# A change to a kernel

A Trainium2 kernel in raw Bass. Each change is traced through the code before it is run; then its result is given, and at the end why.

## The inputs

From the reference program:

~~~python
kernel_name = 'mk_cond_seq_d1_seqx_r4_0b3fc7'
_drawn_inputs = setup_inputs
def setup_inputs(seed: int=0):
    np.random.seed(seed)
    _w = jnp.asarray
    def _rec_inputs():
        import jax
        import jax.numpy as jnp
        _rk = jax.random.key(seed)
        x = -0.0003929 + 0.9999 * jax.random.normal(jax.random.fold_in(_rk, 1), (128, 64, 256), jnp.float32)
        _lenS = 64 - jax.random.randint(jax.random.fold_in(_rk, 7), (128,), 0, max(1, 64 // 4) + 1, jnp.int32)
        _lenS2 = 64 - jax.random.randint(jax.random.fold_in(_rk, 8), (128,), 0, max(1, 64 // 4) + 1, jnp.int32)
        cond_256 = -0.0209273 + 1.04763 * jax.random.normal(jax.random.fold_in(_rk, 11), (128, 64), jnp.float32)
        return (x, cond_256)
    x, cond_256 = _rec_inputs()
    def _L0_cond_setup():
        import jax, jax.numpy as jnp
        import numpy as np
        EPS = 1e-06
        def act_quant(x):
            scale = 127.0 / jnp.clip(jnp.max(jnp.abs(x), axis=-1, keepdims=True), 1e-05, None)
            return jnp.clip(jnp.round(x * scale), -128.0, 127.0) / scale
        def weight_quant(w):
            scale = 1.0 / jnp.clip(jnp.mean(jnp.abs(w)), 1e-05, None)
            return jnp.clip(jnp.round(w * scale), -1.0, 1.0) / scale
        key = jax.random.key(seed)
        k0, k1, k2, k3, k4 = jax.random.split(key, 5)
        B, S, D, FF, C = (4, 1024, 256, 1024, 64)
        return {'x': jax.random.normal(k0, (B, S, D), jnp.float32), 'cond': jax.random.normal(k1, (B, C), jnp.float32), 'norm_w': jax.random.normal(k2, (D, C), jnp.float32) * 0.02, 'up_w': jax.random.normal(k3, (2 * FF, D), jnp.float32) * 0.02, 'down_w': jax.random.normal(k4, (D, FF), jnp.float32) * 0.02}
    _L0_cond_all = _L0_cond_setup()
    _L0_cond_in = {k: v for k, v in _L0_cond_all.items() if k in ('norm_w', 'up_w', 'down_w')}
    del _L0_cond_all
    return {'x': x, 'cond_256': cond_256, 'L0_cond_norm_w': _L0_cond_in['norm_w'], 'L0_cond_up_w': _L0_cond_in['up_w'], 'L0_cond_down_w': _L0_cond_in['down_w']}
def setup_inputs(seed=0):
    import zlib
    import numpy as np
    out = dict(_drawn_inputs(seed))
    spreads = {}
    factors = {'cond_256': 8.0, 'L0_cond_norm_w': 8.0}
    for name, (base, spread) in spreads.items():
        noise = np.random.default_rng([zlib.crc32(name.encode()), seed]).standard_normal(out[name].shape)
        drawn = base * np.exp(spread * noise) if base else spread * noise
        out[name] = jnp.asarray(drawn.astype(out[name].dtype))
    for name, factor in factors.items():
        out[name] = (out[name] * factor).astype(out[name].dtype)
    return out
~~~

## The kernel

This version passes the check below. Parts that the changes do not touch are left out, as marked.

~~~python
import concourse.bass as bass
from concourse import mybir
from contextlib import ExitStack
def cond_bitlinear_ffn(nc: bass.Bass, x, cond_norm, up_wT, down_wT, out):
    fp32, fp16, bf16 = mybir.dt.float32, mybir.dt.float16, mybir.dt.bfloat16
    int16, int32 = mybir.dt.int16, mybir.dt.int32
    ALU, ACT, AX = mybir.AluOpType, mybir.ActivationFunctionType, mybir.AxisListType
    P = 128
    B, S, D = x.shape
    C = cond_norm.shape[0]
    FF = down_wT.shape[0]
    KD = D // P
    NF = FF // P
    NG = 4
    TOK = NG * P
    NT = B * S // TOK
    G = NT * NG
    BT = TOK // S
    SP_B = P // BT
    CW = 512
    NJ = FF // CW
    VAL, GATE = 0, 1
    AHEAD = 2
    F32G = 2
    XS, HS, QS, US, HA = 6, 3, 6, 3, 4
    DEQ, YS, LATE = 16, 4, 5
    W0, W1 = 12, 60
    NP = (W1 - W0) // 2
    NB = KD * 2
    EPS = 1e-6
    QMIN = 1e-5
    TINY = 1e-30
    TOP, H_ROOM = 2.0 ** 10, 2.0 ** -2
    EXP_BITS = 0x7F800000
    x_tiles = x.rearrange("b s d -> (b s) d").rearrange("(t p n) d -> t p (n d)", p=P, n=NG)
    out_tiles = out.rearrange("b s d -> (b s) d").rearrange("(t p n) d -> t p (n d)", p=P, n=NG)
    def quantised(g):
        return max(0, min(G, g - (2 if g < 20 else 1 if g < W1 + 2 else 0)))
    def downed(g):
        behind = 5 if g < 10 else 4 if g < 24 else 3 if g < G else 0
        return max(0, min(G, g - behind))
    def paired(g):
        return W0 <= g < W1
    def hcount(g):
        return g + 1 - F32G if g < W0 else W0 - F32G + g - W1 + 1
    def hgroup(i):
        return i + F32G if i < W0 - F32G else W1 + i - (W0 - F32G)
    def vals(g, j):
        if g < W0:
            return NJ * g + j + 1
        if g < W1:
            return NJ * W0 + g - W0 + 1
        return NJ * W0 + W1 - W0 + NJ * (g - W1) + j + 1
    def hs(g, j):
        if g < W0:
            return NJ * g + j + 1
        if g < W1:
            return NJ * W0 + 3 * ((g - W0) // 2) + (3 if j else 1 + (g - W0) % 2)
        return NJ * W0 + 3 * NP + NJ * (g - W1) + j + 1
    scale_dram = nc.dram_tensor("scale_dram", [B, D], fp32).ap()
    ctx = ExitStack()
    with ctx:
        def sb(name, shape, dt):
            return ctx.enter_context(nc.sbuf_tensor(name, shape, dt))
        def pb(name, shape, dt=fp32):
            return ctx.enter_context(nc.psum_tensor(name, shape, dt))
        def sem(name):
            return ctx.enter_context(nc.semaphore(name))
        ident = sb("ident", [P, P], fp32)
        ident_bf = sb("ident_bf", [P, P], bf16)
        ones = sb("ones", [P, P], fp32)
        half_neg = sb("half_neg", [P, NG], fp32)
        eps = sb("eps", [P, NG], fp32)
        table = sb("table", [P, 1], fp32)
        cn_sb = sb("cn_sb", [C, B + D], fp32)
        cond_sb, norm_sb = cn_sb[:, 0:B], cn_sb[:, B:B + D]
        scaleT = sb("scaleT", [P, KD, BT], fp32)
        hT32 = sb("hT32", [P, F32G, KD, P], fp32)
        cond_rep = sb("cond_rep", [C, BT, SP_B], fp32)
        scale_nat = sb("scale_nat", [P, D], fp32)
        scale_tok = sb("scale_tok", [P, 2, D], fp32)
        maxima = sb("maxima", [P, 1 + 2 * NJ], fp32)
        chunk_max = sb("chunk_max", [P, 2], fp32)
        top = sb("top", [4, NJ], fp32)
        top_low = sb("top_low", [4, NJ], fp32)
        top_pow = sb("top_pow", [4, NJ], fp32)
        top_diag = sb("top_diag", [4, NJ, 4], fp32)
        power = sb("power", [P, 1 + 2 * NJ], fp32)
        recip = sb("recip", [P, 1 + 2 * NJ], fp32)
        comp = sb("comp", [P, NJ, 2], fp32)
        w_in = sb("w_in", [P, NJ, 2, KD, CW], fp32)
        w_hi = sb("w_hi", [P, NJ, 2, KD, CW], fp16)
        w_lo = sb("w_lo", [P, NJ, 2, KD, CW], fp16)
        wt_raw = w_in[:, 0, :, :, :].rearrange("p s k c -> p (s k) c")
        wt_full = w_in[:, 1, :, :, :].rearrange("p s k c -> p (s k) c")
        dw = sb("dw", [P, NF, D], fp32)
        dw_abs = sb("dw_abs", [P, NF, D], bf16)
        dw_int = sb("dw_int", [P, NF, D], int16)
        dw_q = sb("dw_q", [P, NF, D], bf16)
        dsum = sb("dsum", [P, 1], fp32)
        dmean = sb("dmean", [P, 1], fp32)
        drec = sb("drec", [P, 1], fp32)
        dmean127 = sb("dmean127", [P, 1], fp32)
        x_sb = sb("x_sb", [P, XS, NG, D], fp32)
        squares_out = sb("squares_out", [P, 2, NG, D], bf16)
        msq = sb("msq", [P, 2, NG], fp32)
        msq_eps = sb("msq_eps", [P, 2, NG], fp32)
        rms = sb("rms", [P, 2, NG], fp32)
        rms_s = sb("rms_s", [P, 2, NG], fp32)
        h = sb("h", [P, 2, D], fp32)
        h_hl = sb("h_hl", [P, 2, 2, D], fp16)
        hp = sb("hp", [P, 2, 2, NB, P], fp32)
        hp_hl = sb("hp_hl", [P, 2, 2, 2, NB, P], fp16)
        hpT = sb("hpT", [P, 2, 2, 2, NB, P], fp16)
# ... lines 115 to 120 left out
        hT = sb("hT", [P, HS, 2, KD, P], fp16)
        gel = sb("gel", [P, US + 1, CW], fp32)
        act_h = sb("act_h", [P, HA, NJ, CW], fp32)
        tmax = sb("tmax", [P, 2], fp32)
# ... lines 125 to 133 left out
        y_out = sb("y_out", [P, 2, NG, D], fp32)
        ps_gate = [pb(f"ps_gate{i}", [P, CW]) for i in range(US)]
        ps_val = [pb(f"ps_val{i}", [P, CW]) for i in range(US)]
        ps_y = [pb(f"ps_y{i}", [P, CW]) for i in range(2)]
        ps_chainU, ps_one, ps_two = ps_gate[2], ps_gate[1], ps_val[2]
# ... lines 139 to 186 left out
        hmul_ready = sem("hmul_ready")
        h_ready = sem("h_ready")
        tmax_ready = sem("tmax_ready")
        tclip_ready = sem("tclip_ready")
# ... lines 191 to 205 left out
        gelu_ready = sem("gelu_ready")
# ... lines 207 to 216 left out
        gate_ready = sem("gate_ready")
        val_ready = sem("val_ready")
# ... lines 219 to 222 left out
            def load_w(j, s):
                sp.dma_start(w_in[:, j, s, :, :], up_wT[:, j, s, :, :]).then_inc(w_loaded[j][s], 16)
            def load_x(t):
                if t >= XS:
                    sp.wait_ge(y_summed, NG * (t - XS + 1))
                sp.dma_start(x_sb[:, t % XS, :, :].rearrange("p n d -> p (n d)"), x_tiles[t, :, :])\
                    .then_inc(x_loaded[t % XS], 16)
            def load_scale(t):
                if t == 1:
                    sp.wait_ge(scale_stored, 16)
                if t >= 2:
                    last = NG * (t - 1) - 1
                    if paired(last):
                        sp.wait_ge(pair_mul, last - W0 + 1)
                    else:
                        sp.wait_ge(hmul_ready, hcount(last))
                rows = scale_dram[BT * t:BT * (t + 1), :].unsqueeze(1).broadcast_to([BT, SP_B, D])
                sp.dma_start(scale_tok[:, t % 2, :], rows).then_inc(scale_loaded[t % 2], 16)
            def turn_h(g):
                i = hcount(g) - 1
                sp.wait_ge(lo_ready, hcount(g))
                if i >= HS:
                    sp.wait_ge(val_ready, vals(hgroup(i - HS), NJ - 1))
                sp.dma_start_transpose(out=hT[:, i % HS, :, :, :].rearrange("p s k t -> p (s k) t"),
                                       in_=h_hl[:, g % 2, :, :].rearrange("p s d -> p (s d)"))\
                    .then_inc(hT_loaded[i % HS], 16)
            def turn_pair(i, part):
                sp.wait_ge(pair_lo, 2 * i + part + 1)
                if i >= 2:
                    sp.wait_ge(two_ready, 2 * (i - 1))
                sp.dma_start_transpose(out=hpT[:, i % 2, part, :, :, :].rearrange("p s b t -> p (s b) t"),
                                       in_=hp_hl[:, i % 2, part, :, :, :].rearrange("p s b t -> p (s b t)"))\
                    .then_inc((own_loaded, sums_loaded)[part][i % 2], 16)
            def turn_q(g):
                sp.wait_ge(q_ready, g + 1)
                if g >= QS:
                    sp.wait_ge(y_ready, g - QS + 1)
                sp.dma_start_transpose(out=qT[:, g % QS, :, :], in_=q_bf[:, g % 2, :])\
                    .then_inc(qT_loaded[g % QS], 16)
            def store(t):
                sp.wait_ge(y_summed, NG * (t + 1))
                sp.dma_start(out_tiles[t, :, :], y_out[:, t % 2, :, :].rearrange("p n d -> p (n d)"))\
                    .then_inc(y_stored[t % 2], 16)
# ... lines 266 to 280 left out
            def loads(g):
                t, n = g // NG, g % NG
                if n == (0 if paired(g) else 2) and t + 2 < NT:
                    load_scale(t + 2)
                if g in (4, 6, 9):
                    load_x({4: 3, 6: 4, 9: 5}[g])
                done, before = downed(g - 2) // NG, downed(g - 3) // NG
                for i in range(before, min(done, NT - 1)):
                    store(i)
                    if i + XS < NT:
                        load_x(i + XS)
            def turn_quantised(g):
                for i in range(quantised(g - 1), min(quantised(g), G - 1)):
                    turn_q(i)
# ... lines 295 to 331 left out
        def _(pool):
            def rms_of(t, lo=0, hi=NG):
                i = t + 1 if t or lo else 0
                pool.wait_ge(msq_ready, i + 1)
                nc.gpsimd.tensor_tensor(msq_eps[:, t % 2, lo:hi], msq[:, t % 2, lo:hi], eps[:, lo:hi], ALU.add)\
                    .then_inc(rms_step, 1)
                pool.wait_ge(rms_step, i + 1)
                if t >= 2:
                    pool.wait_ge(rms_s_ready, t - 1)
                if t == 2:
                    pool.wait_ge(h_ready, NJ * F32G)
                nc.gpsimd.tensor_tensor(rms[:, t % 2, lo:hi], msq_eps[:, t % 2, lo:hi], half_neg[:, lo:hi], ALU.pow)\
                    .then_inc(rms_ready, 1)
            def low_part(g):
                pool.wait_ge(hi_ready, hcount(g))
                nc.gpsimd.tensor_tensor(h_hl[:, g % 2, 1, :], h[:, g % 2, :], h_hl[:, g % 2, 0, :], ALU.subtract)\
                    .then_inc(lo_ready, 1)
            def pair_sums(i):
                pool.wait_ge(pair_mul, 2 * i + 2)
                if i >= 2:
                    pool.wait_ge(pair_lo, 2 * (i - 1))
                own, sums = hp[:, i % 2, 0, :, :], hp[:, i % 2, 1, :, :]
                nc.gpsimd.tensor_tensor(sums[:, 0, :], own[:, 2, :], own[:, 3, :], ALU.add).then_inc(pair_sum, 1)
                nc.gpsimd.tensor_tensor(sums[:, 2, :], own[:, 0, :], own[:, 2, :], ALU.subtract).then_inc(pair_sum, 1)
                pool.wait_ge(pair_sum, 4 * i + 1)
                nc.gpsimd.tensor_tensor(sums[:, 1, :], sums[:, 0, :], own[:, 0, :], ALU.subtract).then_inc(pair_sum, 1)
                pool.wait_ge(pair_sum, 4 * i + 3)
                nc.gpsimd.tensor_tensor(sums[:, 3, :], own[:, 1, :], sums[:, 1, :], ALU.subtract).then_inc(pair_sum, 1)
            def pair_low(i, part):
                pool.wait_ge(pair_hi, 2 * i + part + 1)
                nc.gpsimd.tensor_tensor(hp_hl[:, i % 2, part, 1, :, :], hp[:, i % 2, part, :, :],
                                        hp_hl[:, i % 2, part, 0, :, :], ALU.subtract).then_inc(pair_lo, 1)
            def pair_second(i):
                g = W0 + 2 * i + 1
                pool.wait_ge(val_added, 2 * i + 1)
                pool.wait_ge(gelu_ready, NJ * (g + 1))
                pool.wait_ge(qint_ready, g - HA + 1)
                nc.gpsimd.tensor_tensor(act_h[:, g % HA, 1, :], val_two[:, :], gel[:, US, :], ALU.mult)\
                    .then_inc(pair_h, 1)
            def weight_sum(n):
                if n == 0:
                    pool.wait_ge(wlo_ready, 2)
                    pool.wait_ge(whi_ready, 2)
                    pool.wait_ge(val_ready, NJ * F32G)
                    pool.wait_ge(w_loaded[1][GATE], 16)
                    pool.wait_ge(w_loaded[1][VAL], 16)
                if n % 2 == 1:
                    pool.wait_ge(wt_sum, n)
                left, right = ((w_in[:, 1, VAL, 0, :], w_in[:, 1, GATE, 0, :]), (w_in[:, 1, VAL, 1, :], wt_raw[:, 0, :]),
                               (w_in[:, 1, VAL, 1, :], w_in[:, 1, VAL, 0, :]), (w_in[:, 1, GATE, 1, :], wt_raw[:, 1, :]))[n]
                nc.gpsimd.tensor_tensor(wt_raw[:, n, :], left, right, ALU.subtract).then_inc(wt_sum, 1)
            def weight_sum_low(n):
                pool.wait_ge(wt_scaled, n + 1)
                nc.gpsimd.tensor_tensor(wt_lo[:, n, :], wt_full[:, n, :], wt_hi[:, n, :], ALU.subtract).then_inc(wt_ready, 1)
            def sum_y(g):
                t, n = g // NG, g % NG
                if n == 0 and t >= 2:
                    pool.wait_ge(y_stored[t % 2], 16 * (t // 2))
                if g >= G - LATE:
                    pool.wait_ge(q_ready, G)
                pool.wait_ge(y_scaled, g + 1)
                nc.gpsimd.tensor_tensor(y_out[:, t % 2, n, :], y_sc[:, g % YS, :], x_sb[:, t % XS, n, :], ALU.add)\
                    .then_inc(y_summed, 1)
            nc.gpsimd.memset(half_neg[:, :], -0.5).then_inc(const_ready, 1)
            nc.gpsimd.memset(eps[:, :], EPS).then_inc(const_ready, 1)
            nc.gpsimd.memset(ident[:, :], 0.0).then_inc(const_ready, 1)
            nc.gpsimd.memset(ones[:, :], 1.0).then_inc(const_ready, 1)
            pool.wait_ge(const_ready, 4)
            nc.gpsimd.affine_select(out=ident[:, :], in_=ident[:, :], compare_op=ALU.not_equal, fill=1.0,
                                    base=0, pattern=[[-1, P]], channel_multiplier=1).then_inc(const_ready, 1)
            nc.gpsimd.memset(tmax_last[:, :], QMIN).then_inc(identb_ready, 1)
            pool.wait_ge(const_ready, 5)
            nc.gpsimd.tensor_copy(ident_bf[:, :], ident[:, :]).then_inc(identb_ready, 1)
            rms_of(0, 0, F32G)
            rms_of(0, F32G, NG)
            low_part(2)
            low_part(3)
            rms_of(1)
            def sum_downed(g):
                for i in range(downed(g - 2), min(downed(g - 1), G - 1)):
                    sum_y(i)
            def next_rms(g):
                if g % NG == 1 and g // NG + 1 < NT:
                    rms_of(g // NG + 1)
            for g in range(F32G, W0):
                if g + AHEAD < W0:
                    low_part(g + AHEAD)
                else:
                    pair_sums(g + AHEAD - W0)
                    pair_low(g + AHEAD - W0, 0)
                    pair_low(g + AHEAD - W0, 1)
                sum_downed(g)
                next_rms(g)
                if 4 <= g < 8:
                    weight_sum(g - 4)
                if 7 <= g < 11:
                    weight_sum_low(g - 7)
            rms_of(W0 // NG + 1)
            for i in range(NP):
                g = W0 + 2 * i
                if i >= 1:
                    pair_second(i - 1)
                sum_downed(g)
                if i + 2 < NP:
                    pair_sums(i + 2)
                    pair_low(i + 2, 0)
                    pair_low(i + 2, 1)
                elif i + 2 == NP:
                    low_part(W1)
                    low_part(W1 + 1)
                if g % NG == 2 and g // NG + 2 < NT:
                    rms_of(g // NG + 2)
                sum_downed(g + 1)
            pair_second(NP - 1)
            for g in range(W1, G + 2):
                if g + AHEAD < G:
                    low_part(g + AHEAD)
                sum_downed(g)
        @block.scalar
        def _(act):
            def square(t, n):
                if t == 0 and n < F32G:
                    act.wait_ge(x_first[n], 16)
                elif n == 0 or (t == 0 and n == F32G):
                    act.wait_ge(x_loaded[t % XS], 16 * (t // XS + 1))
                if n == 0 and t >= 2:
                    act.wait_ge(rms_ready, t)
                return nc.scalar.activation(squares_out[:, t % 2, n, :], x_sb[:, t % XS, n, :], ACT.Square,
                                            scale=D ** -0.5, accum_out=msq[:, t % 2, n:n + 1])
            def high_part(g):
                i = hcount(g) - 1
                act.wait_ge(hmul_ready, hcount(g))
                if i >= 2:
                    act.wait_ge(hT_loaded[(i - 2) % HS], 16 * ((i - 2) // HS + 1))
                nc.scalar.copy(h_hl[:, g % 2, 0, :], h[:, g % 2, :]).then_inc(hi_ready, 1)
            def w_high(j):
                act.wait_ge(recip_ready, 1 + j)
                for s in (GATE, VAL):
                    col = 1 + 2 * j + (s if j == 0 else 0)
                    nc.scalar.activation(w_hi[:, j, s, :, :], w_in[:, j, s, :, :], ACT.Copy,
                                         scale=recip[:, col:col + 1]).then_inc(whi_ready, 1)
            def gelu(u):
                g, j = u // NJ, u % NJ
                if g < F32G:
                    act.wait_ge(rms_ready, 1)
                    scale = rms[:, 0, g:g + 1]
                else:
                    scale = comp[:, j, GATE:GATE + 1]
                if g == F32G:
                    act.wait_ge(comp_ready, j + 1)
                if u >= NJ * W1:
                    before = ((W1 - 2, 0), (W1 - 1, 0), (W1 - 2, 1))[u % US] if u < NJ * W1 + US else divmod(u - US, NJ)
                    act.wait_ge(h_ready, hs(*before))
                elif u >= US:
                    act.wait_ge(h_ready, u - US + 1)
                act.wait_ge(gate_ready, u + 1)
                nc.scalar.activation(gel[:, u % US, :], ps_gate[u % US][:, :], ACT.Gelu, scale=scale)\
                    .then_inc(gelu_ready, 1)
            def pair_high(i, part):
                if part == 0:
                    act.wait_ge(pair_mul, 2 * i + 2)
                else:
                    act.wait_ge(pair_sum, 4 * i + 4)
                if i >= 2:
                    act.wait_ge((own_loaded, sums_loaded)[part][i % 2], 16 * (i // 2))
                nc.scalar.copy(hp_hl[:, i % 2, part, 0, :, :], hp[:, i % 2, part, :, :]).then_inc(pair_hi, 1)
            def pair_copy(i, n):
                act.wait_ge(u_ready, 3 * i + n + 1)
                if n == 0:
                    act.wait_ge(gelu_ready, NJ * W0 + 4 * i - (2 if i else 0))
                    nc.scalar.copy(ps_one[:, :], ps_chainU[:, :]).then_inc(u_copied, 1)
                else:
                    if i >= 1:
                        act.wait_ge(val_added, 2 * i if n == 1 else 2 * i - 1)
                    nc.scalar.activation((u_two, u_three)[n - 1][:, :], ps_chainU[:, :], ACT.Copy, scale=comp[:, 1, VAL:VAL + 1])\
                        .then_inc(u_copied, 1)
            def pair_gelu(i, n):
                u, g = NJ * W0 + 4 * i + n, W0 + 2 * i + n // 2
                place = (0, 2, 1, US)[n]
                if n == 3:
                    if i >= 1:
                        act.wait_ge(pair_h, i)
                elif i >= 1:
                    act.wait_ge(h_ready, hs(g - 2, n % 2))
                else:
                    act.wait_ge(h_ready, NJ * W0 - US + place + 1)
                act.wait_ge(gate_ready, u + 1)
                bank = (ps_gate[0], ps_one, ps_gate[0], ps_chainU)[n]
                nc.scalar.activation(gel[:, place, :], bank[:, :], ACT.Gelu, scale=comp[:, n % 2, GATE:GATE + 1])\
                    .then_inc(gelu_ready, 1)
            def pair_quantise(g):
                act.wait_ge(trec127_ready, g - W0 + 4)
                act.wait_ge(q_ready, g - 1)
                nc.scalar.activation(q_int[:, g % 2, :], act_h[:, g % HA, :, :].rearrange("p j c -> p (j c)"), ACT.Copy,
                                     scale=trec127[:, g % 2:g % 2 + 1]).then_inc(qint_ready, 1)
            def weight_sum_high(n):
                act.wait_ge(wt_sum, n + 1)
                nc.scalar.activation(wt_hi[:, n, :], wt_raw[:, n, :], ACT.Copy, scale=recip[:, 3:4]).then_inc(wt_hi_ready, 1)
            def weight_sum_full(n):
                if n == 0:
                    act.wait_ge(wt_sum, 4)
                    act.wait_ge(wlo_ready, 4)
                    act.wait_ge(whi_ready, 4)
                nc.scalar.activation(wt_full[:, n, :], wt_raw[:, n, :], ACT.Copy, scale=recip[:, 3:4]).then_inc(wt_scaled, 1)
            def last_take():
                act.wait_ge(last_turned[0], 1)
                nc.scalar.copy(qT[:, (G - 1) % QS, 0:NF // NJ, :].rearrange("p f t -> p (f t)"),
                               ps_gate[2][:, :].bitcast(bf16)[:, 0:CW]).then_inc(last_qT[0], 1)
            def scale_y(g):
                if g >= YS:
                    act.wait_ge(y_summed, g - YS + 1)
                act.wait_ge(deq_ready, g + 1)
                act.wait_ge(y_ready, g + 1)
                nc.scalar.activation(y_sc[:, g % YS, :], ps_y[g % 2][:, 0:D], ACT.Copy,
                                     scale=deq[:, g % DEQ:g % DEQ + 1]).then_inc(y_scaled, 1)
            for n in range(F32G):
                nc.scalar.dma_start(x_sb[:, 0, n, :], x_tiles[0, :, n * D:(n + 1) * D]).then_inc(x_first[n], 16)
            act.wait_ge(const_ready, 1)
            nc.scalar.activation(table[:, :], half_neg[:, 0:1], ACT.Gelu).then_inc(table_ready, 1)
            square(0, 0)
            square(0, 1).then_inc(msq_ready, 1)
            square(0, 2)
            square(0, 3).then_inc(msq_ready, 1)
            gelu(0)
            gelu(1)
            w_high(0)
            high_part(2)
            square(1, 0)
            square(1, 1)
            gelu(2)
            high_part(3)
            square(1, 2)
            square(1, 3).then_inc(msq_ready, 1)
            w_high(1)
            def scale_downed(g):
                for i in range(downed(g - 2), min(downed(g - 1), G - 1)):
                    if i == G - 2:
                        last_take()
                    scale_y(i)
            def squares(t, n):
                if 2 <= t < NT:
                    square(t, n)
                    ins = square(t, n + 1)
                    if n == 2:
                        ins.then_inc(msq_ready, 1)
            for g in range(F32G, W0):
                gelu(NJ * g - 1)
                if g + AHEAD < W0:
                    high_part(g + AHEAD)
                else:
                    pair_high(g + AHEAD - W0, 0)
                scale_downed(g)
                if g == 3:
                    act.wait_ge(dw_loaded, 16)
                    nc.scalar.activation(dw_abs[:, :, :], dw[:, :, :], ACT.Abs, accum_out=dsum[:, :])\
                        .then_inc(dsum_ready, 1)
                if g == 5:
                    act.wait_ge(drec_ready, 1)
                    nc.scalar.activation(dw_int[:, :, :], dw[:, :, :], ACT.Copy, scale=drec[:, 0:1])\
                        .then_inc(dwint_ready, 1)
                if 6 <= g < 10:
                    weight_sum_high(g - 6)
                if 8 <= g < 10:
                    weight_sum_full(2 * (g - 8))
                    weight_sum_full(2 * (g - 8) + 1)
                if g % NG < 2:
                    squares(g // NG + 1, 2 * (g % NG))
                elif g + 2 >= W0:
                    squares(W0 // NG + 1, 2 * (g + 2 - W0))
                    pair_high(g + 2 - W0, 1)
                gelu(NJ * g)
            gelu(NJ * W0 - 1)
            for i in range(NP):
                g = W0 + 2 * i
                pair_copy(i, 0)
                scale_downed(g)
                pair_gelu(i, 0)
                pair_copy(i, 1)
                for n in range(quantised(g - 1), quantised(g)):
                    pair_quantise(n)
                pair_gelu(i, 1)
                pair_copy(i, 2)
                squares(g // NG + 2, g % NG)
                if i + 2 < NP:
                    pair_high(i + 2, 0)
                elif i + 2 == NP:
                    high_part(W1)
                pair_gelu(i, 2)
                pair_gelu(i, 3)
                if i + 2 < NP:
                    pair_high(i + 2, 1)
                elif i + 2 == NP:
                    high_part(W1 + 1)
                scale_downed(g + 1)
                for n in range(quantised(g), quantised(g + 1)):
                    pair_quantise(n)
            for g in range(W1, G + 2):
                if W1 < g <= G:
                    gelu(NJ * g - 1)
                if g + AHEAD < G:
                    high_part(g + AHEAD)
                scale_downed(g)
                if g < G:
                    gelu(NJ * g)
        @block.vector
        def _(dve):
            count = [0]
            def chain(ins):
                count[0] += 1
                ins.then_inc(setup_step, 1)
                dve.wait_ge(setup_step, count[0])
            def power_of_two(i, lo, hi):
                n = hi - lo
                dve.wait_ge(row_ready, i + 1)
                chain(nc.vector.tensor_reduce(top[0:n, i:i + 1], ps_chain[0:n, 0:P], AX.X, ALU.max))
                chain(nc.vector.tensor_scalar(top_low[0:n, i:i + 1], top[0:n, i:i + 1], TINY, 1.0 / TOP, ALU.max, ALU.mult))
                chain(nc.vector.tensor_scalar(top_pow[0:n, i:i + 1].bitcast(int32), top_low[0:n, i:i + 1].bitcast(int32),
                                              EXP_BITS, None, ALU.bitwise_and))
                nc.vector.tensor_scalar(top_diag[0:n, i, 0:n], ident[0:n, 0:n], top_pow[0:n, i:i + 1], None, ALU.mult)\
                    .then_inc(top_ready, 1)
            def take_power(i, lo, hi):
                dve.wait_ge(spread_ready, i + 1)
                nc.vector.reciprocal(recip[:, lo:hi], ps_chain[:, P:P + hi - lo]).then_inc(recip_ready, 1)
                chain(nc.vector.tensor_copy(power[:, lo:hi], ps_chain[:, P:P + hi - lo]))
            def weight_comp(j):
                lo = 1 + 2 * j
                both = power[:, lo:lo + 2] if j == 0 else power[:, lo:lo + 1].broadcast_to([P, 2])
                nc.vector.tensor_scalar(comp[:, j, :], both, power[:, 0:1], 1.0 / H_ROOM, ALU.mult, ALU.mult)\
                    .then_inc(comp_ready, 1)
            def first_scale():
                dve.wait_ge(scaleT_summed, 1)
                nc.vector.tensor_scalar(scaleT[:, :, :].rearrange("p k b -> p (k b)"), ps_scaleT[:, 0:KD * BT], 1.0, None,
                                        ALU.add).then_inc(scaleT_ready, 1)
                dve.wait_ge(scaleT_ready, 1)
            def take_xT(g):
                dve.wait_ge(xT_turned, g + 1)
                nc.vector.tensor_tensor(hT32[:, g, :, :].rearrange("p k (b s) -> p (k b) s", s=SP_B),
                                        ps_xT[:, 0:D].rearrange("p (c s) -> p c s", s=SP_B),
                                        scaleT[:, :, :].rearrange("p k b -> p (k b)").unsqueeze(2)
                                        .broadcast_to([P, KD * BT, SP_B]), ALU.mult).then_inc(hT32_ready, 1)
            def scale_max():
                dve.wait_ge(nat_summed, 1)
                nc.vector.tensor_scalar(scale_nat[:, :], ps_nat[:, 0:D], 1.0, None, ALU.add).then_inc(scale_ready, 1)
                dve.wait_ge(scale_ready, 1)
                nc.vector.tensor_reduce(maxima[:, 0:1], scale_nat[:, :], AX.X, ALU.max, apply_absolute_value=True)\
                    .then_inc(wmax_ready, 1)
            def scale_first_tile():
                dve.wait_ge(rep_summed, 1)
                nc.vector.tensor_scalar(scale_tok[:, 0, :], ps_rep[:, 0:D], 1.0, None, ALU.add)\
                    .then_inc(scale0_ready, 1)
            def weight_max(j, s):
                col = 1 + 2 * j + s
                dve.wait_ge(w_loaded[j][s], 16)
                if j == 0:
                    nc.vector.tensor_reduce(maxima[:, col:col + 1], w_in[:, j, s, :, :], AX.XY, ALU.max,
                                            apply_absolute_value=True).then_inc(wmax_ready, 1)
                    return
                nc.vector.tensor_reduce(chunk_max[:, s:s + 1], w_in[:, j, s, :, :], AX.XY, ALU.max,
                                        apply_absolute_value=True).then_inc(chunk_ready, 1)
# ... lines 691 to 694 left out
            def weight_low(j, s):
                col = 1 + 2 * j + (s if j == 0 else 0)
                dve.wait_ge(whi_ready, 2 * j + (1 if s == GATE else 2))
                nc.vector.scalar_tensor_tensor(w_lo[:, j, s, :, :], w_in[:, j, s, :, :], recip[:, col:col + 1],
                                               w_hi[:, j, s, :, :], ALU.mult, ALU.subtract).then_inc(wlo_ready, 1)
            def scale_rms(t):
                dve.wait_ge(rms_ready, t + 2)
                nc.vector.tensor_scalar(rms_s[:, t % 2, :], rms[:, t % 2, :], recip[:, 0:1], H_ROOM, ALU.mult, ALU.mult)\
                    .then_inc(rms_s_ready, 1)
            def scale_h(g):
# ... lines 705 to 714 left out
                if paired(g):
# ... lines 716 to 718 left out
                    nc.vector.scalar_tensor_tensor(hp[:, i % 2, 0, KD * m:KD * (m + 1), :].rearrange("p k c -> p (k c)"),
                                                   x_sb[:, t % XS, n, :], rms_s[:, t % 2, n:n + 1], scale_tok[:, t % 2, :],
                                                   ALU.mult, ALU.mult).then_inc(pair_mul, 1)
                    return
                if hcount(g) > 2:
                    dve.wait_ge(lo_ready, hcount(g) - 2)
                nc.vector.scalar_tensor_tensor(h[:, g % 2, :], x_sb[:, t % XS, n, :], rms_s[:, t % 2, n:n + 1],
                                               scale_tok[:, t % 2, :], ALU.mult, ALU.mult).then_inc(hmul_ready, 1)
            def combine(u):
# ... lines 728 to 736 left out
                dve.wait_ge(val_ready, vals(g, j))
                nc.vector.scalar_tensor_tensor(act_h[:, g % HA, j, :], ps_val[u % US][:, :], scale, gel[:, u % US, :],
                                               ALU.mult, ALU.mult).then_inc(h_ready, 1)
            def pair_first_chunk(i, m):
                g = W0 + 2 * i + m
                dve.wait_ge(gelu_ready, NJ * g + 1)
                dve.wait_ge(val_ready, vals(g, 0))
                nc.vector.scalar_tensor_tensor(act_h[:, g % HA, 0, :], ps_val[m][:, :], comp[:, 0, VAL:VAL + 1],
                                               gel[:, m, :], ALU.mult, ALU.mult).then_inc(h_ready, 1)
            def pair_add(i, m):
                dve.wait_ge(two_ready, 2 * i + 2 - m)
                dve.wait_ge(u_copied, 3 * i + 2 + m)
                if i >= 1:
                    if m == 1:
                        dve.wait_ge(pair_h, i)
                    else:
                        dve.wait_ge(h_ready, hs(W0 + 2 * i - 2, 1))
                nc.vector.scalar_tensor_tensor((val_one, val_two)[m][:, :], ps_two[:, :], comp[:, 1, VAL:VAL + 1],
                                               (u_two, u_three)[m][:, :], ALU.mult, ALU.add).then_inc(val_added, 1)
            def pair_first(i):
                g = W0 + 2 * i
                pair_add(i, 0)
                dve.wait_ge(val_added, 2 * i + 2)
                dve.wait_ge(gelu_ready, NJ * (g + 1))
                nc.vector.tensor_tensor(act_h[:, g % HA, 1, :], val_one[:, :], gel[:, 2, :], ALU.mult).then_inc(h_ready, 1)
            def token_scale(g):
                i = g % 2
                if paired(g) and i == 1:
                    dve.wait_ge(h_ready, hs(g, 0))
                    dve.wait_ge(pair_h, (g - W0) // 2 + 1)
                else:
                    dve.wait_ge(h_ready, hs(g, 1))
                nc.vector.tensor_reduce(tmax[:, i:i + 1], act_h[:, g % HA, :, :], AX.XY, ALU.max,
                                        apply_absolute_value=True).then_inc(tmax_ready, 1)
# ... lines 771 to 775 left out
            def dequant_scale(g):
                if g >= DEQ:
                    dve.wait_ge(y_scaled, g - DEQ + 1)
                nc.vector.tensor_scalar(deq[:, g % DEQ:g % DEQ + 1], tclip[:, g % 2:g % 2 + 1], dmean127[:, 0:1], None,
                                        ALU.mult).then_inc(deq_ready, 1)
            def quantise(g, there=False):
                i = g % 2
                if there:
                    dve.wait_ge(qint_ready, g + 1)
                    dve.wait_ge(qT_loaded[(g - 2) % QS], 16 * ((g - 2) // QS + 1))
                    nc.vector.tensor_copy(q_bf[:, i, :], q_int[:, i, :]).then_inc(q_ready, 1)
                    return
                dve.wait_ge(trec_ready, g + 1)
                nc.vector.tensor_scalar(q_int[:, i, :], act_h[:, g % HA, :, :].rearrange("p j c -> p (j c)"),
# ... lines 790 to 794 left out
            def last_part(lo, hi, i):
                u = NJ * G - 1
                dve.wait_ge(gelu_ready, u + 1)
                dve.wait_ge(last_half, i + 1)
                nc.vector.scalar_tensor_tensor(act_h[:, (G - 1) % HA, NJ - 1, lo:hi], ps_val[(u + i) % US][:, 0:hi - lo],
                                               comp[:, NJ - 1, VAL:VAL + 1], gel[:, u % US, lo:hi], ALU.mult, ALU.mult)\
                    .then_inc(last_h, 1)
                dve.wait_ge(last_h, i + 1)
                nc.vector.tensor_reduce(tmax_last[:, 1 + i:2 + i], act_h[:, (G - 1) % HA, NJ - 1, lo:hi], AX.X, ALU.max,
                                        apply_absolute_value=True).then_inc(last_max, 1)
            def last_group():
                g, i = G - 1, (G - 1) % 2
                dve.wait_ge(identb_ready, 1)
                dve.wait_ge(h_ready, hs(G - 1, 0))
                nc.vector.tensor_reduce(tmax_last[:, 0:1], act_h[:, g % HA, 0, :], AX.X, ALU.max,
                                        apply_absolute_value=True).then_inc(last_max, 1)
# ... lines 811 to 826 left out
            def down_weight_mean():
                dve.wait_ge(dtotal_ready, 1)
                chain(nc.vector.tensor_scalar(dmean[:, :], ps_y[1][:, 0:1], 1.0 / (D * FF), QMIN, ALU.mult, ALU.max))
                nc.vector.reciprocal(drec[:, :], dmean[:, :]).then_inc(drec_ready, 1)
                chain(nc.vector.tensor_scalar(dmean127[:, :], dmean[:, :], 1.0 / 127.0, None, ALU.mult))
            def ternary_down_weights():
                dve.wait_ge(dwint_ready, 1)
                nc.vector.tensor_scalar(dw_q[:, :, :], dw_int[:, :, :], 1.0, -1.0, ALU.min, ALU.max)\
                    .then_inc(dw_ready, 1)
# ... lines 836 to 866 left out
            def quantise_step(g):
                for i in range(quantised(g - 1), quantised(g)):
                    token_scale(i)
                    if g >= 4:
                        dequant_scale(i)
                    quantise(i)
            def scale_step(g):
                for n in range(quantised(g - 1), quantised(g)):
                    token_scale(n)
                    dequant_scale(n)
                    dve.wait_ge(trec_ready, n + 1)
                    dve.wait_ge(qint_ready, n - 1)
                    nc.vector.tensor_scalar(trec127[:, n % 2:n % 2 + 1], trec[:, n % 2:n % 2 + 1], 127.0, None, ALU.mult)\
                        .then_inc(trec127_ready, 1)
# ... lines 881 to 926 left out
        def _(pe):
            def keep_awake(n):
                for _ in range(n):
                    nc.tensor.transpose(ps_awake[:, 0:P], ident[:, :], ident[:, :])
            def first_scale():
                for k in range(KD):
                    ins = nc.tensor.matmul(ps_scaleT[:, k * BT:(k + 1) * BT], norm_sb[:, k * P:(k + 1) * P],
                                           cond_sb[:, 0:BT], start=True, stop=True)
                ins.then_inc(scaleT_summed, 1)
            def turn_x(g):
                pe.wait_ge(x_first[g], 16)
                if g >= 1:
                    pe.wait_ge(hT32_ready, g)
                for k in range(KD):
                    ins = nc.tensor.transpose(ps_xT[:, k * P:(k + 1) * P], x_sb[:, 0, g, k * P:(k + 1) * P], ident[:, :])
                ins.then_inc(xT_turned, 1)
            def rows(i, lo, hi, ready):
                pe.wait_ge(wmax_ready, ready)
                if i >= 1:
                    pe.wait_ge(recip_ready, i)
                nc.tensor.transpose(ps_chain[0:hi - lo, 0:P], maxima[:, lo:hi], ident[:, :]).then_inc(row_ready, 1)
            def spread(i, lo, hi):
                pe.wait_ge(top_ready, i + 1)
                n = hi - lo
                nc.tensor.matmul(ps_chain[:, P:P + n], ones[0:n, :], top_diag[0:n, i, 0:n], start=True, stop=True)\
                    .then_inc(spread_ready, 1)
            def project_f32(bank, g, j, s):
                for k in range(KD):
                    ins = nc.tensor.matmul(bank[:, :], hT32[:, g, k, :], w_in[:, j, s, k, :], start=(k == 0),
                                           stop=(k == KD - 1))
                return ins
            def project(bank, g, j, s):
                if paired(g):
                    i, m = divmod(g - W0, 2)
                    parts = hpT[:, i % 2, 0, :, KD * m:KD * (m + 1), :]
                else:
                    parts = hT[:, (hcount(g) - 1) % HS, :, :, :]
                for k in range(KD):
                    nc.tensor.matmul(bank[:, :], parts[:, 0, k, :], w_hi[:, j, s, k, :], start=(k == 0), stop=False)
                    if g == F32G and k == 0:
                        pe.wait_ge(wlo_ready, 2 * j + (1 if s == GATE else 2))
                    nc.tensor.matmul(bank[:, :], parts[:, 0, k, :], w_lo[:, j, s, k, :], start=False, stop=False)
                for k in range(KD):
                    ins = nc.tensor.matmul(bank[:, :], parts[:, 1, k, :], w_hi[:, j, s, k, :], start=False,
                                           stop=(k == KD - 1))
                return ins
            def product(bank, i, part, b, hi, lo, start):
                left = hpT[:, i % 2, part, :, b, :]
                nc.tensor.matmul(bank[:, :], left[:, 0, :], hi, start=start, stop=False, skip_group_check=not start)
                nc.tensor.matmul(bank[:, :], left[:, 0, :], lo, start=False, stop=False, skip_group_check=not start)
                return nc.tensor.matmul(bank[:, :], left[:, 1, :], hi, start=False, stop=True, skip_group_check=not start)
            def own_weight(s, k):
                return w_hi[:, 1, s, k, :], w_lo[:, 1, s, k, :]
            def sum_weight(n):
                return wt_hi[:, n, :], wt_lo[:, n, :]
            def pair(i):
                g = W0 + 2 * i
                pe.wait_ge(own_loaded[i % 2], 16 * (i // 2 + 1))
                pe.wait_ge(gelu_ready, NJ * g)
                product(ps_chainU, i, 0, 0, *own_weight(GATE, 0), True).then_inc(u_ready, 1)
                project(ps_gate[0], g, 0, GATE).then_inc(gate_ready, 1)
                downs(g)
                pe.wait_ge(u_copied, 3 * i + 1)
                pe.wait_ge(sums_loaded[i % 2], 16 * (i // 2 + 1))
                if i == 0:
                    pe.wait_ge(wt_ready, 4)
                product(ps_chainU, i, 1, 1, *sum_weight(1), False).then_inc(u_ready, 1)
                pe.wait_ge(h_ready, hs(g - 2, 0) if i else NJ * W0 - 2)
                project(ps_val[0], g, 0, VAL).then_inc(val_ready, 1)
                product(ps_one, i, 0, 1, *own_weight(GATE, 1), False).then_inc(gate_ready, 1)
                pe.wait_ge(u_copied, 3 * i + 2)
                product(ps_chainU, i, 1, 2, *sum_weight(2), False).then_inc(u_ready, 1)
                if i:
                    pe.wait_ge(val_added, 2 * i)
                else:
                    pe.wait_ge(h_ready, NJ * W0)
                product(ps_two, i, 1, 0, *sum_weight(0), True).then_inc(two_ready, 1)
                pe.wait_ge(gelu_ready, NJ * g + 1)
                project(ps_gate[0], g + 1, 0, GATE).then_inc(gate_ready, 1)
                pe.wait_ge(u_copied, 3 * i + 3)
                product(ps_chainU, i, 0, 3, *sum_weight(3), False).then_inc(gate_ready, 1)
                pe.wait_ge(h_ready, hs(g - 1, 0) if i else NJ * W0 - 1)
                project(ps_val[1], g + 1, 0, VAL).then_inc(val_ready, 1)
                downs(g + 1)
                pe.wait_ge(val_added, 2 * i + 1)
                product(ps_two, i, 1, 3, *own_weight(VAL, 1), False).then_inc(two_ready, 1)
            def half(u, s):
                g, j = u // NJ, u % NJ
                if NJ * W1 <= u < NJ * W1 + US:
                    if s == GATE:
                        pe.wait_ge(gelu_ready, NJ * W1)
                    elif u % US < 2:
                        pe.wait_ge(h_ready, hs(W1 - 2 + u % US, 0))
                    else:
                        pe.wait_ge(val_added, 2 * NP)
                elif u >= US:
                    if s == GATE:
                        pe.wait_ge(gelu_ready, u - US + 1)
                    else:
                        pe.wait_ge(h_ready, hs(*divmod(u - US, NJ)))
                if g < F32G:
                    if g == 0:
                        pe.wait_ge(w_loaded[j][s], 16)
                    if j == 0 and s == GATE:
                        pe.wait_ge(hT32_ready, g + 1)
                else:
                    if g == F32G:
                        pe.wait_ge(whi_ready, 2 * j + (1 if s == GATE else 2))
                    if j == 0 and s == GATE:
                        i = hcount(g) - 1
                        pe.wait_ge(hT_loaded[i % HS], 16 * (i // HS + 1))
                into = project_f32 if g < F32G else project
                if s == GATE:
                    into(ps_gate[u % US], g, j, s).then_inc(gate_ready, 1)
                else:
                    into(ps_val[u % US], g, j, s).then_inc(val_ready, 1)
            def last_val():
                g, j, u = G - 1, NJ - 1, NJ * G - 1
                left = hT[:, (hcount(g) - 1) % HS, :, :, :]
                for i in range(2):
                    lo, hi = i * CW // 2, (i + 1) * CW // 2
                    pe.wait_ge(h_ready, hs(*divmod(u - US + i, NJ)))
                    bank = ps_val[(u + i) % US]
                    parts = [(left[:, p, k, :], w, k) for p, w in ((0, w_hi), (0, w_lo), (1, w_hi)) for k in range(KD)]
                    for m, (part, w, k) in enumerate(parts):
                        ins = nc.tensor.matmul(bank[:, 0:CW // 2], part, w[:, j, VAL, k, lo:hi], start=(m == 0),
                                               stop=(m == len(parts) - 1))
                    ins.then_inc(last_half, 1)
            def last_turn():
                pe.wait_ge(identb_ready, 2)
                pe.wait_ge(gelu_ready, NJ * G)
                pe.wait_ge(q_ready, G)
                for j in range(NJ):
                    bank = (ps_gate[2], ps_gate[0])[j][:, :].bitcast(bf16)
                    for f in range(NF // NJ):
                        c = j * CW + f * P
                        ins = nc.tensor.transpose(bank[:, f * P:(f + 1) * P], q_bf[:, (G - 1) % 2, c:c + P], ident_bf[:, :])
                    ins.then_inc(last_turned[j], 1)
            def last_down():
                g = G - 1
                pe.wait_ge(y_scaled, g - 1)
                for f in range(NF):
                    if f % (NF // NJ) == 0:
                        pe.wait_ge(last_qT[f // (NF // NJ)], 1)
                    ins = nc.tensor.matmul(ps_y[g % 2][:, 0:D], qT[:, g % QS, f, :], dw_q[:, f, :], start=(f == 0),
                                           stop=(f == NF - 1))
                ins.then_inc(y_ready, 1)
            def down(g):
                if g == 0:
                    pe.wait_ge(dw_ready, 1)
                if g >= 2:
                    pe.wait_ge(y_scaled, g - 1)
                pe.wait_ge(qT_loaded[g % QS], 16 * (g // QS + 1))
                for f in range(NF):
                    ins = nc.tensor.matmul(ps_y[g % 2][:, 0:D], qT[:, g % QS, f, :], dw_q[:, f, :], start=(f == 0),
                                           stop=(f == NF - 1))
                ins.then_inc(y_ready, 1)
# ... lines 1084 to 1108 left out
            def downs(g):
                for i in range(downed(g - 1), min(downed(g), G - 1)):
                    if i == G - 2:
                        last_turn()
                    down(i)
            def step(g):
                for u in range(NJ * g, NJ * (g + 1)):
                    half(u, GATE)
                    if u < NJ * G - 1:
                        half(u, VAL)
                    else:
                        last_val()
# ... lines 1121 to 1134 left out
def chunks_first(up_w):
    ff, k = 512, 128
    w = up_w.reshape(2, up_w.shape[0] // (2 * ff), ff, up_w.shape[1] // k, k)
    return w.transpose(4, 1, 0, 3, 2).copy()
def kernel(x, cond_256, L0_cond_norm_w, L0_cond_up_w, L0_cond_down_w):
    import numpy as _np
# ... lines 1141 to 1150 left out
    args = [nc.dram_tensor(name, a.shape, _mybir.dt.from_np(a.dtype), kind="ExternalInput").ap()
            for name, a in laid_out.items()]
    out = nc.dram_tensor("out", laid_out["x"].shape, _mybir.dt.float32, kind="ExternalOutput").ap()
    cond_bitlinear_ffn(nc, *args, out)
    r = _run(nc, [laid_out], core_ids=[0])
    return r.results[0]["out"]
~~~

## The check

Each version is built for the chip and then run in the instruction-level simulator with its race detector on. The run must end, and the outputs must be finite and agree with the reference within bounds. A version can fail by a data race, a semaphore race, a deadlock, NaN or inf, wrong values, a read of memory that it has not written, or a refusal by the build. The simulator fills memory that was never written with NaN and refuses most reads of bytes that still belong to an earlier tile. The race detector takes semaphore waits and drains, with what follows from them, as order. Queue order serves between TensorE's matmuls and transposes, except in the row-tile case below; on another engine it does not order a compute instruction's write after an earlier compute instruction's read, whatever the distance. It also counts as data races, when nothing orders them, two engines on one PSUM bank and 32-partition quadrant, reads included; two matmuls from different row tiles of one tiling mode into one bank and quadrant; and two Pool instructions in which different Q7 cores both read or both write the same 16 partitions, the cores being counted from each operand's start partition. A wait on an engine's compute instruction covers its earlier compute instructions. Most reads of SBUF or PSUM bytes last written under another tensor's name are refused, padding included.

## Change 1, to the kernel above

~~~diff
--- before.py
+++ after.py
@@ -24,7 +24,7 @@
     F32G = 2
     XS, HS, QS, US, HA = 6, 3, 6, 3, 4
     DEQ, YS, LATE = 16, 4, 5
-    W0, W1 = 12, 60
+    W0, W1 = 8, 60
     NP = (W1 - W0) // 2
     NB = KD * 2
     EPS = 1e-6
@@ -45,6 +45,8 @@
         return g + 1 - F32G if g < W0 else W0 - F32G + g - W1 + 1
     def hgroup(i):
         return i + F32G if i < W0 - F32G else W1 + i - (W0 - F32G)
+    def last_unit(place):
+        return NJ * W0 - 1 - (NJ * W0 - 1 - place) % US
     def vals(g, j):
         if g < W0:
             return NJ * g + j + 1
@@ -422,10 +424,13 @@
                     pair_low(g + AHEAD - W0, 1)
                 sum_downed(g)
                 next_rms(g)
-                if 4 <= g < 8:
-                    weight_sum(g - 4)
-                if 7 <= g < 11:
-                    weight_sum_low(g - 7)
+                if g < 6:
+                    weight_sum(g - 2)
+                if g == 5:
+                    weight_sum_low(0)
+                if g >= 6:
+                    weight_sum_low(g - 5)
+            weight_sum_low(3)
             rms_of(W0 // NG + 1)
             for i in range(NP):
                 g = W0 + 2 * i
@@ -514,7 +519,7 @@
                 elif i >= 1:
                     act.wait_ge(h_ready, hs(g - 2, n % 2))
                 else:
-                    act.wait_ge(h_ready, NJ * W0 - US + place + 1)
+                    act.wait_ge(h_ready, last_unit(place) + 1)
                 act.wait_ge(gate_ready, u + 1)
                 bank = (ps_gate[0], ps_one, ps_gate[0], ps_chainU)[n]
                 nc.scalar.activation(gel[:, place, :], bank[:, :], ACT.Gelu, scale=comp[:, n % 2, GATE:GATE + 1])\
@@ -589,11 +594,11 @@
                     act.wait_ge(drec_ready, 1)
                     nc.scalar.activation(dw_int[:, :, :], dw[:, :, :], ACT.Copy, scale=drec[:, 0:1])\
                         .then_inc(dwint_ready, 1)
-                if 6 <= g < 10:
-                    weight_sum_high(g - 6)
-                if 8 <= g < 10:
-                    weight_sum_full(2 * (g - 8))
-                    weight_sum_full(2 * (g - 8) + 1)
+                if 3 <= g < 7:
+                    weight_sum_high(g - 3)
+                if g >= 6:
+                    weight_sum_full(2 * (g - 6))
+                    weight_sum_full(2 * (g - 6) + 1)
                 if g % NG < 2:
                     squares(g // NG + 1, 2 * (g % NG))
                 elif g + 2 >= W0:
@@ -991,7 +996,7 @@
                 if i == 0:
                     pe.wait_ge(wt_ready, 4)
                 product(ps_chainU, i, 1, 1, *sum_weight(1), False).then_inc(u_ready, 1)
-                pe.wait_ge(h_ready, hs(g - 2, 0) if i else NJ * W0 - 2)
+                pe.wait_ge(h_ready, hs(g - 2, 0) if i else last_unit(0) + 1)
                 project(ps_val[0], g, 0, VAL).then_inc(val_ready, 1)
                 product(ps_one, i, 0, 1, *own_weight(GATE, 1), False).then_inc(gate_ready, 1)
                 pe.wait_ge(u_copied, 3 * i + 2)
@@ -1005,7 +1010,7 @@
                 project(ps_gate[0], g + 1, 0, GATE).then_inc(gate_ready, 1)
                 pe.wait_ge(u_copied, 3 * i + 3)
                 product(ps_chainU, i, 0, 3, *sum_weight(3), False).then_inc(gate_ready, 1)
-                pe.wait_ge(h_ready, hs(g - 1, 0) if i else NJ * W0 - 1)
+                pe.wait_ge(h_ready, hs(g - 1, 0) if i else last_unit(1) + 1)
                 project(ps_val[1], g + 1, 0, VAL).then_inc(val_ready, 1)
                 downs(g + 1)
                 pe.wait_ge(val_added, 2 * i + 1)
~~~

### Trace

1. The hunks.
- `W0` goes from 12 to 8. This touches `NP`, `paired`, `hcount`, `hgroup`, `vals`, `hs` and every loop bounded by W0.
- New `last_unit(place)`: index arithmetic only.
- Pool: `weight_sum` moves to g = 2..5. `weight_sum_low(0)` goes to g = 5, (1) to g = 6, (2) to g = 7 and (3) after the loop (wt_raw, wt_lo, wt_sum, wt_ready).
- `pair_gelu`: the i = 0 wait on h_ready that guards gel[place].
- ACT: `weight_sum_high` moves to g = 3..6, `weight_sum_full` to g = 6 and 7 (wt_hi, wt_full, wt_scaled).
- PE `pair(0)`: two h_ready waits, before ps_val[0] and ps_val[1].

2. Constants. There are 8192 tokens, so NT = 16 and G = 64. NJ = 2, KD = 2, US = 3, NP = (60-8)/2 = 26. Pair i starts at 8+2i; the last, i = 25, at 58. W0 stays a multiple of 4 and even, so the parities of h, h_hl, tmax and the tiles hold. W1 is unchanged and 2·60 = 120 divides by 3, so the hand-over there keeps its bank map.

3. Does anything else assume that NJ·W0 divides by 3? It was 24 and is now 16. Units before the pairs use u % 3: unit 13 uses bank 1, 14 bank 2, 15 bank 0. `last_unit(0)` = 15-(15%3) = 15; `last_unit(1)` = 15-(14%3) = 13; `last_unit(2)` = 15-(13%3) = 14. All are right. With 24 they give 21, 22 and 23, the old values.

4. PE `pair(0)` by bank. `pe.wait_ge(gelu_ready, NJ * g)` is 16, so all three ps_gate banks have been read before chainU (ps_gate[2]) and ps_gate[0] are written. ps_val[0] waits h_ready 16 (unit 15) and ps_val[1] waits 14 (unit 13). ps_two is ps_val[2], behind `pe.wait_ge(h_ready, NJ * W0)` = 16, which covers unit 14. ps_one is ps_gate[1]: ACT copies into it after u_ready 1, and PE accumulates after u_copied 1. Its has_written bits were set by unit 13, so the product adds to the copied seed, as the Trainium skill's PSUM page states. ACT's own earlier GELUs cannot conflict with that copy, since `pair_copy(0, 0)` waits gelu_ready 16.

5. gel slots. pair_gelu(0,0) writes gel[0] after h_ready 16, n = 1 writes gel[2] after 15, n = 2 writes gel[1] after 14, and n = 3 uses slot 3, previously unused. All readers are covered.

6. Is h_ready 16 now demanded too early? pair_gelu(0,0) formerly needed unit 21 of 24; now it needs the last unit. combine(15) needs val_ready 16, issued before PE's `pair(0)`, and gelu_ready 16, issued before ACT's `pair_copy(0, 0)`. `hs(8,0)` = 17 requires combine(15) to come before pair_first_chunk. The vector loop that places it is left out. A cycle would need an instruction such as quantise(5, there=True) in front of combine(15); no printed line shows one.

7. Pool weight sums. At g = 2, after low_part(4), n = 0 waits wlo_ready 2, whi_ready 2, val_ready 4 and both w_loaded[1]. val_ready 4 means all f32 projections are over, so wt_raw (w_in[:,0]) is free of PE; wlo 2 and whi 2 clear DVE and ACT. Can the early wait starve something? PE at group 2 itself needs all of wlo 1..4, and lo_ready for groups 2 and 3 came before the loop; low_part(4) has run. weight_low depends on whi_ready, and w_high(0) and w_high(1) precede ACT's loop. No cycle. n = 1 and n = 3 wait wt_sum 1 and 3, which cover the wt_raw rows they read.

8. ACT side. weight_sum_high(0) at g = 3 waits wt_sum 1 (Pool g = 2); n = 3 at g = 6 waits wt_sum 4 (Pool g = 5). weight_sum_full(0) at g = 6 waits wt_sum 4, wlo 4 and whi 4 before overwriting w_in[:,1]. Its readers, among them PE f32 (carried through wt_sum by val_ready 4), weight_low and Pool's differences, are all ordered.

9. Pool against ACT deadlock. Pool g = 5 order: low_part(7), rms_of(2), weight_sum(3), weight_sum_low(0), the last waiting wt_scaled 1. ACT g = 6 runs gelu(11), then pair_high(0,0), which waits pair_mul 2. Those multiplies need rms_s of tile 2, and rms_of(2) already ran. Then high(3), full(0), full(1) follow, so Pool is freed. Pool g = 6: pair_sums(0), pair_low(0,0), pair_low(0,1). pair_high(0,1) comes after squares(3,0) on ACT, which need load_x(3) (SP g = 4) and rms_ready 3. Pool g = 7 needs pair_high(1,0) and (1,1) and, for sum_y(0), scale_y(0), all from ACT g = 7. weight_sum_low(3) waits wt_scaled 4, also ACT g = 7. PE's `wt_ready, 4` at pair 0 is then met.

10. RMS sequence. Pool runs tiles 0, 0, 1, then tile 2 (g = 5), tile 3 (after the loop), tile 4 (g = 10). ACT msq_ready: 2, 3, 4 at g = 5, 5 at g = 7, then squares(4) at g = 8 and 10. rms_of(3) waits 5: matched. square(4,0) waits rms_ready 4, reached by tile 2.

11. Loads. load_scale(3) at g = 6 waits hmul_ready hcount(7) = 6, the last unpaired multiply before W1. load_scale(4) at g = 8 has last = 11, paired, pair_mul 4, reached at step 7. load_x(4) at g = 6 precedes its use at g = 8. load_x(5) at g = 9 falls in the pair loop; the callers are left out.

12. Quantisation hand-over. quantised(7) = 5, quantised(8) = 6, so pair_quantise(5) waits trec127_ready 5-8+4 = 1 and q_ready 4. pair_second(0), g = 9, waits qint_ready 6, met by that instruction. downed(10)-downed(9) = 2, so pair 1 runs down(4) and down(5); down(5) waits y_scaled 4, from scale_y(3), which ACT issues after pair_copy(1,0), whose chainU product is earlier on PE. It closes.

13. Return to single groups. hcount(60) = 7, i = 6, slot 0; turn_h waits hgroup(3) = 5, vals(5,1) = 12, the prior holder. h_hl slot 0 was last group 6, i-2 = 4: right. For u = 120, hs(58,0), and for u = 122, val_added 52 = 2·NP, agree.

14. Weighing. No fault appears. Four more groups use the paired product, whose arithmetic is unchanged, so values should stay in bounds. The riskiest new access is ACT's early overwrite of w_in[:,1] by weight_sum_full, closed by `act.wait_ge(wt_sum, 4)` with wlo and whi at 4. What remains open is the left-out vector and sync loops. A pass is expected.

Verdict before the run: it passes the check (chance of passing: 80 in 100).

### Result

The version passed the check. It also gave the right result on a Trainium2 chip.

## Why change 1 passed

A near version failed with a data race:

~~~text
RaceCondition: Single-core race (core 0)
WRITE(gel) without proper synchronization with prior op READ(gel) which is DVE instruction #93, but this WRITE is only synchronized with DVE instructions through #85.
Prior Instruction I-2757 : DVE TensorScalarPtr wait:S[val_ready]>=16 out=[dt.float32@act_h_set+3584:[[4096, 128], [1, 512]]] in=[dt.float32@ps_val0_set:[[512, 128], [1, 512]], dt.float32@comp_set+2:[[4, 128], [1, 1]], dt.float32@gel_set:[[2048, 128], [1, 512]]] op0=AluOpType.mult reverse0=False op1=AluOpType.mult reverse1=False apply_transpose=False is_tensor_scalar_addr=False is_scalar_tensor_tensor=True is_tensor_tensor_scan=False negate_second_output=False  update:S[h_ready]++1
[cut]
~~~

From that version to this one:

~~~diff
--- before.py
+++ after.py
@@ -46,4 +46,6 @@
     def hgroup(i):
         return i + F32G if i < W0 - F32G else W1 + i - (W0 - F32G)
+    def last_unit(place):
+        return NJ * W0 - 1 - (NJ * W0 - 1 - place) % US
     def vals(g, j):
         if g < W0:
@@ -518,5 +520,5 @@
                     act.wait_ge(h_ready, hs(g - 2, n % 2))
                 else:
-                    act.wait_ge(h_ready, NJ * W0 - US + place + 1)
+                    act.wait_ge(h_ready, last_unit(place) + 1)
                 act.wait_ge(gate_ready, u + 1)
                 bank = (ps_gate[0], ps_one, ps_gate[0], ps_chainU)[n]
@@ -995,5 +997,5 @@
                     pe.wait_ge(wt_ready, 4)
                 product(ps_chainU, i, 1, 1, *sum_weight(1), False).then_inc(u_ready, 1)
-                pe.wait_ge(h_ready, hs(g - 2, 0) if i else NJ * W0 - 2)
+                pe.wait_ge(h_ready, hs(g - 2, 0) if i else last_unit(0) + 1)
                 project(ps_val[0], g, 0, VAL).then_inc(val_ready, 1)
                 product(ps_one, i, 0, 1, *own_weight(GATE, 1), False).then_inc(gate_ready, 1)
@@ -1009,5 +1011,5 @@
                 pe.wait_ge(u_copied, 3 * i + 3)
                 product(ps_chainU, i, 0, 3, *sum_weight(3), False).then_inc(gate_ready, 1)
-                pe.wait_ge(h_ready, hs(g - 1, 0) if i else NJ * W0 - 1)
+                pe.wait_ge(h_ready, hs(g - 1, 0) if i else last_unit(1) + 1)
                 project(ps_val[1], g + 1, 0, VAL).then_inc(val_ready, 1)
                 downs(g + 1)
~~~

The cut makes `NJ * W0` 16, which is not a multiple of US = 3. Units before the pairs use slot u % 3, so the last users of slots 0, 1 and 2 are units 15, 13 and 14, not 13, 14 and 15 in order. `pair_gelu(0, 0)` writes `gel[:, 0, :]`, so it needs `h_ready` 16; `act.wait_ge(h_ready, last_unit(place) + 1)` gives 16.

The near version's `NJ * W0 - US + place + 1` gives 14. Its message names the read left exposed: `val_ready>=16`, `ps_val0`, `act_h_set+3584` (3·1024 + 512: group 7, second chunk) and gel at offset 0, which is `combine` for unit 15. The writer is not printed; by the code it is likely `pair_gelu(0, 0)`.

The same slip left `project(ps_val[0], g, 0, VAL)` waiting for 14 where unit 15's read needs 16. `last_unit(0) + 1` repairs that; no run reported it.

With W0 = 12 the old formula was right, because 24 divides by 3: slots 0, 1, 2 ended at units 21, 22, 23. The deciding rule comes from the code's u % US slot map; the message confirms it: a buffer's writer must be ordered after that buffer's last reader, here by its wait.

The trace in hindsight. The forecast was right. Steps 3 to 5 decided it: they noticed that 16 does not divide by 3, found last units 15, 13 and 14, and recovered 21, 22 and 23 at the old W0. Recounted, the waits of 16, 15 and 14 on the `gel` slots and of 16 and 14 on `ps_val` hold.

Steps 6 and 11 leaned on left-out vector and sync lines; the pass settles their doubts about order and deadlock in the simulator, and the chip gave the right result too. Step 14 called the `w_in` overwrite the riskiest access; the near run shows the `gel` slot breaking.

To carry over. When a change moves the boundary of a phase that rotates through slots, recompute the last user of each slot modulo the slot count; a wait formula may have held only because the old boundary was a multiple of it.
